# A change to a kernel

A Trainium2 kernel in raw Bass. Each change is traced through the code before it is run; then its result is given, and at the end why.

## The inputs

From the reference program:

~~~python
kernel_name = 'mk_gnn_preln_d4_gnn_r32_1e4fd7'
~~~

The reference program's inputs, by name, type and shape:

~~~text
x: float32 [3125, 256]
src: int32 [50000]
dst: int32 [50000]
edge_attr_64: float32 [50000, 64]
edge_weight: float32 [50000]
L1_gnn_Wq: float32 [256, 256]
L1_gnn_bq: float32 [256]
L1_gnn_Wk: float32 [256, 256]
L1_gnn_bk: float32 [256]
L1_gnn_Wv: float32 [256, 256]
L1_gnn_bv: float32 [256]
L1_gnn_We: float32 [256, 64]
L1_gnn_Wskip: float32 [256, 256]
L1_gnn_bskip: float32 [256]
L2_gnn_W0: float32 [256, 256]
L2_gnn_att_src0: float32 [1, 8, 32]
L2_gnn_att_dst0: float32 [1, 8, 32]
L2_gnn_b0: float32 [256]
L2_gnn_W1: float32 [64, 256]
L2_gnn_att_src1: float32 [1, 1, 64]
L2_gnn_att_dst1: float32 [1, 1, 64]
L2_gnn_b1: float32 [64]
L3_gnn_W: float32 [256, 256]
L3_gnn_W_e: float32 [64, 256]
L3_gnn_att_src: float32 [8, 32]
L3_gnn_att_dst: float32 [8, 32]
L3_gnn_att_edge: float32 [8, 32]
L3_gnn_bias: float32 [256]
L3_gnn_gamma: float32 [256]
L3_gnn_beta: float32 [256]
~~~

## The kernel

This version passes the check below. Parts that the changes do not touch are left out, as marked.

~~~python
from contextlib import ExitStack, contextmanager
import math
import numpy as np
import concourse.bass as bass
from concourse import mybir
F32 = mybir.dt.float32
I32 = mybir.dt.int32
BF16 = mybir.dt.bfloat16
ALU = mybir.AluOpType
ACT = mybir.ActivationFunctionType
AX = mybir.AxisListType
P = 125
N = 3125
ROWS = 128
NT = N // P
E = 50000
ET = E // P
D = 256
ED = 64
H = 8
C = D // H
ROT = 256
SLOT = 128
# ... lines 24 to 30 left out
UB = 2
GROUPS = 512
SCATTER_TILES = 8
LEVELS = 7
# ... lines 35 to 38 left out
    def __init__(self, eng, sem, base=0):
        self.eng, self.sem, self.base, self.n = eng, sem, base, 0
# ... lines 41 to 53 left out
        ph.sem = take
# ... lines 55 to 63 left out
def pool_wait(pool, sem, value):
    pool.wait_ge(sem, value)
    pool.nop(nofuse=True)
# ... lines 67 to 71 left out
        dv = ph.sem("c_dve")
# ... lines 73 to 87 left out
                c.then(dve.tensor_scalar(con["after"][:], con["iota"][:, 0:128], con["part"][:, 0:1], None, ALU.is_gt))
def rotation_list_phase(nc, con, w_e, src_e, dst_e, rlist, pay, pos, due, later):
    with phase(nc) as ph:
        sb = lambda n, s, d=F32: ph.enter_context(nc.sbuf_tensor(n, s, d))
        sem = lambda n: ph.sem(n)
        ident, after, ones = con["ident"], con["after"], con["ones"]
# ... lines 94 to 106 left out
        (loaded, padset, filled, dv, angles, waves, versions, offsets, counted, spread, needed, rowed) = (
            sem(f"l0_{n}") for n in ("loaded", "padset", "filled", "dve", "angles", "waves", "versions", "offsets",
                                     "counted", "spread", "needed", "rowed"))
# ... lines 110 to 227 left out
def rotation_phase(nc, con, rlist, MT, pay, pos, due):
    with phase(nc) as ph:
        sb = lambda n, s, d=F32: ph.enter_context(nc.sbuf_tensor(n, s, d))
        sem = lambda n: ph.sem(n)
        ident, after, iota, iota1, part = (con[k] for k in ("ident", "after", "iota", "iota1", "part"))
# ... lines 233 to 241 left out
        last = sb("r_last", [128, 2, UB, 256])
# ... lines 243 to 245 left out
        psum = lambda n, w=512: ph.enter_context(nc.psum_tensor(n, [128, w], F32))
# ... lines 247 to 250 left out
        dv = sem("r_dve")
        writes, rows, built, uset, zset, fset, fsub, vset, vcp, mset, applied, minit, tset = (
# ... lines 253 to 263 left out
        def count(eng):
# ... lines 265 to 269 left out
        with nc.Block() as block:
            @block.sync
            def _(sp):
                def load(i, p):
# ... lines 274 to 276 left out
                    row = (i * 2 + p) * UB * SLOT
# ... lines 278 to 319 left out
            def _(dve):
# ... lines 321 to 367 left out
                def add(m, u):
                    at = m * UB + u + 1
                    dve.wait_ge(mset, at)
                    dve.tensor_tensor(M[:], M[:], ps_m[:].rearrange("p (h c) -> p h c", h=2), ALU.add).then_inc(applied, 1)
                    dve.wait_ge(applied, at)
# ... lines 373 to 411 left out
            def _(act):
# ... lines 413 to 415 left out
                def body(i):
                    for p in range(2):
# ... lines 418 to 421 left out
                        for k in range(LEVELS):
                            parts = slice(1, 3) if k == 0 else slice(0, 1) if k == LEVELS - 1 else slice(0, 3, 2) if k == LEVELS - 2 else slice(0, 3)
# ... lines 424 to 503 left out
PAIR = 2
USED = (ET // PAIR + NT - 1) * PAIR
CH = 16
STEPS = USED
# ... lines 508 to 512 left out
G = 4
GP = G // PAIR
ROUND = 4
STAIRS = ROUND * GP
# ... lines 517 to 522 left out
RUN = 16
CHUNKS = STEPS // RUN
assert RUN * H == 128 and RUN == STAIRS * PAIR
HW = C + 1
MW = H * HW
RW = MW + H
LANE = RUN + 1
def graph_phase(nc, con, g, src2, dst2, dst_e, live, targets, lanes, flags, loads, a, w):
    with phase(nc) as ph:
        sb = lambda n, s, d=F32: ph.enter_context(nc.sbuf_tensor(n, s, d))
        sem = lambda n: ph.sem(n)
        ident, ones, part = con["ident"], con["ones"], con["part"]
        B = NT - 1
# ... lines 536 to 554 left out
        ps_t = ph.enter_context(nc.psum_tensor("g_pst", [128, 512], F32))
        ps_c = ph.enter_context(nc.psum_tensor("g_psc", [128, 512], F32))
        ps_x = [ph.enter_context(nc.psum_tensor(f"g_psx{a}", [128, 512], F32)) for a in range(3)]
        dv, iot, loaded, compared, counted, kset, gathered, turned = (
            sem(f"g_{n}") for n in ("dve", "iota", "loaded", "compared", "counted", "kset", "gathered", "turned"))
        lived, written, divided, brought = sem("g_lived"), sem("g_written"), sem("g_divided"), sem("g_brought")
        nearset, sideset, nextset, ended, laned, padded, flagged = sem("g_nearset"), sem("g_sideset"), sem("g_nextset"), sem("g_ended"), sem("g_laned"), sem("g_padded"), sem("g_flagged")
        with nc.Block() as block:
# ... lines 563 to 614 left out
            def _(dve):
# ... lines 616 to 680 left out
                for a in range(2):
                    now, prior = (sides[:, a, k:k + STEPS].rearrange("a (c s) -> a c s", s=RUN)[:, :, ::-1 if a else 1] for k in (1, 0))
# ... lines 683 to 686 left out
def dense_phase(nc, con, layer, X, acc, ntab, weight, width, bias, tables, base=None, settle=False, loads=()):
    U = 5
    with phase(nc) as ph:
        sb = lambda n, s, d=F32: ph.enter_context(nc.sbuf_tensor(f"d{layer}_{n}", s, d))
        sem = lambda n: ph.sem(f"d{layer}_{n}")
# ... lines 692 to 699 left out
        ps_t = [ph.enter_context(nc.psum_tensor(f"d{layer}_pst{b}", [128, 512], F32)) for b in range(2)]
        ps_o = [ph.enter_context(nc.psum_tensor(f"d{layer}_pso{b}", [128, 512 * banks], F32)) for b in range(3)]
        dv, spread, rooted, ready, hset, tset, tcopied, mmdone, evac = (
            sem(n) for n in ("dve", "spread", "rooted", "ready", "hset", "tset", "tcopied", "mmdone", "evac"))
# ... lines 704 to 706 left out
        with nc.Block() as block:
            @block.vector
            def _(dve):
# ... lines 710 to 715 left out
                with dve.Fori(0, NT) as n:
                    x = X[:, bass.ds(n, 1), :].rearrange("p a d -> p (a d)")
                    if settle:
                        m = acc[:, bass.ds(n, 1), 0:MW].rearrange("p a (h c) -> p (a h) c", h=H)[:, :, 0:C]
                        dve.tensor_tensor(m, m, inv[:, bass.ds(n, 1), :].rearrange("p a h -> p (a h)").unsqueeze(2).to_broadcast([P, H, C]), ALU.mult).then_inc(settled, 1)
# ... lines 721 to 724 left out
                dve.wait_ge(dv, NT)
# ... lines 726 to 737 left out
                def body(i):
                    for u in range(U):
# ... lines 740 to 747 left out
                        elif layer == 1:
                            dve.tensor_tensor(stage[:, u, :], o, bias[:], ALU.add).then_inc(evac, 1)
                            dve.wait_ge(evac, n + 1)
                            parts = lambda k: stage[:, u, k * D:(k + 1) * D].rearrange("p (h c) -> p h c", h=H)
                            dve.tensor_tensor(moved[:, u, :].rearrange("p (h c) -> p h c", h=H)[:, :, 0:C], parts(2), parts(1), ALU.subtract).then_inc(lined, 1)
                            dve.tensor_copy(ntab[:, bass.ds(n, 1), 0:D].rearrange("p a d -> p (a d)"), stage[:, u, 0:D]).then_inc(dv, 1)
                            dve.tensor_tensor(x, x, stage[:, u, 3 * D:4 * D], ALU.add).then_inc(dv, 1)
                        else:
# ... lines 756 to 758 left out
                            dve.tensor_copy(stage[:, u, MW:RW], o[:, D:D + H]).then_inc(lined, 1)
                            if layer == 2:
                                dve.wait_ge(lined, n + 1)
                                dve.tensor_tensor(ntab[:, bass.ds(n, 1), H:2 * H].rearrange("p a d -> p (a d)"), o[:, D + H:D + 2 * H],
                                                  stage[:, u, MW:RW], ALU.add).then_inc(slanted, 1)
# ... lines 764 to 770 left out
                if layer == 2:
                    dve.wait_ge(slanted, NT)
                    dve.scalar_tensor_tensor(ntab[:, :, H:2 * H], ntab[:, :, H:2 * H], 0.2, ntab[:, :, H:2 * H], ALU.mult, ALU.max).then_inc(slanted, 1)
            if layer:
                @block.gpsimd
                def _(pool):
                    if settle:
                        pool_wait(pool, settled, 2 * NT + 2)
                    pool.memset(acc[:], 0.0).then_inc(cleared, 1)
                    pool.wait_ge(cleared, 1)
            @block.scalar
            def _(act):
# ... lines 783 to 785 left out
                def body(i):
# ... lines 787 to 792 left out
                    for u in range(U):
                        n = i * U + u
                        act.wait_ge(tset, n + 1)
                        act.copy(ht[:, u], ps_t[u % 2][:, 0:2 * P].rearrange("p (a m) -> p a m", a=2)).then_inc(tcopied, 1)
# ... lines 797 to 824 left out
            if stores:
                @block.sync
                def _(sp):
                    for to, at in loads:
                        sp.dma_start(to, at).then_inc(brought, 16)
                    def body(i):
                        for u in range(U):
                            n = i * U + u
                            if layer == 1:
                                sp.wait_ge(lined, n + 1)
                                sp.dma_start(tables[0][bass.ds(n * P, P), 0:D], stage[:, u, D:2 * D]).then_inc(stored[u], 16)
                                sp.dma_start(tables[0][bass.ds(n * P, P), D:D + MW], moved[:, u, :]).then_inc(stored[u], 16)
# ... lines 837 to 840 left out
                    for u in range(U):
                        sp.wait_ge(stored[u], 16 * stores * (NT // U))
                    if loads:
                        sp.wait_ge(brought, 16 * len(loads))
def load_stairs(eng, g, at):
    return eng.value_load(g["stairs"][0:1, bass.ds(at, 1)], min_val=0, max_val=(1 << 24) - 1)
def behind(word, j):
    return (word >> FIELD_AT[j]) & ((1 << j.bit_length()) - 1)
def node_tiles(nc, word, b):
    first = word & 31
    tiles = [first + behind(word, j) if j else first for j in range(b * GP, b * GP + GP)]
    return [nc.s_assert_within(t, 0, NT - 1, skip_runtime_bounds_check_because="a count of NT - 1 borders") for t in tiles]
def load_attributes(nc, sp, i, b, word, attr, attr_t, done):
    first = (i * STAIRS - (word & 31)) * (PAIR * P)
    for v in range(GP):
        j = b * GP + v
        edge = first + j * PAIR * P if j == 0 else first + j * PAIR * P - behind(word, j) * (PAIR * P)
        edge = nc.s_assert_within(edge, 0, E - PAIR * P, skip_runtime_bounds_check_because="the staircase stays inside the edge tiles")
        sp.dma_start(attr[v], attr_t[:, bass.ds(edge, PAIR * P)]).then_inc(done, 16)
def load_borders(sp, borders, lane, flag, c, h, done):
    sp.dma_start(lane[:, h], borders[0][:, bass.ds(c, 1), :].rearrange("(o a) c x -> o a (c x)", o=1)).then_inc(done[h], 16)
    sp.dma_start(flag[:, h].rearrange("q a e -> q (a e)"), borders[1][:, bass.ds(c, 1), :].rearrange("q c x -> q (c x)")).then_inc(done[h], 16)
def blend_phase(nc, con, g, acc, queries, table, targets, attr_t, we, we3, edge_parts, borders):
    B = RUN // G
    LEAD = B + B // 2
    SHIFTED = (1, 3)
    SCALE = 1.0 / math.sqrt(C)
    WIDE = D + MW
    with phase(nc) as ph:
        sb = lambda n, s, d=F32: ph.enter_context(nc.sbuf_tensor(f"b_{n}", s, d))
        sem = lambda n: ph.sem(f"b_{n}")
        psum = lambda n, w: ph.enter_context(nc.psum_tensor(f"b_{n}", [128, w], F32))
        ident = con["ident"]
        istage = sb("istage", [ROWS, 2, RUN], I32)
        rows = sb("rows", [ROWS, 2, RUN, WIDE])
        places = sb("places", [P, 2, RUN * P], BF16)
        attr = sb("attr", [128, B, PAIR * P])
# ... lines 878 to 887 stand in the diff
        lane_ends = sb("lane_ends", [1, 2 * (H * LANE + 1)])
# ... lines 889 to 895 stand in the diff
        peak_t = ps_t[:, 0:P]
        most_e = ps_t[0:P, 0:128]
        ends_row = ps_t[0:1, 128:384]
        ends = ends_row.rearrange("a (k s h) -> a k h s", k=2, h=H)
        starts = ps_t[:, 384:386]
        factor = ps_t[0:P, 392:392 + H]
        staged, setup, broad, hot_ts, hotset, keyed, askset, copied, used, valued, multiplied, scored = (
            sem(n) for n in ("staged", "setup", "broad", "hot_t", "hot", "keyed", "askset", "copied", "used", "valued", "multiplied", "scored"))
# ... lines 904 to 910 stand in the diff
        loaded, laned, kept = ([sem(f"{n}{k}") for k in range(2)] for n in ("loaded", "laned", "kept"))
        def halves(eng, body):
            body(0, 0)
            body(1, 1)
            with eng.Fori(1, CHUNKS // 2 - 1) as i:
                body(i * 2, 0)
                body(i * 2 + 1, 1)
            body(CHUNKS - 2, 0)
            body(CHUNKS - 1, 1)
# ... lines 920 to 922 left out
        def known(c, n):
            return isinstance(c, int) and c < n
        def ends_at(c, n):
            return isinstance(c, int) and c >= n
        def block_at(c, h, k):
            e = c + k // B
            return None if known(e, 0) or ends_at(e, CHUNKS) else (e, (h + k // B) % 2, k % B)
        with nc.Block() as block:
            @block.gpsimd
# ... lines 932 to 942 stand in the diff
                                    pool.wait_ge(gathered[(1 - h) * B + k], (c - 1 - (1 - h)) * 8 * G + 16 * G)
                                pool.nop(nofuse=True)
                            stage(c + 1, 1 - h)
                        for u in range(G):
                            s = b * G + u
                            pool.indirect_dma_start(out=rows[:, h, s, :], out_offset=None, in_=table,
# ... lines 949 to 959 stand in the diff
                        keep(c - 2, h)
                        sp.wait_ge(broad, (c - 1) * B)
                        sp.wait_ge(peaked, c - 1)
                        sp.nop(nofuse=True)
                    sp.dma_start(places[:, h], targets[:, bass.ds(c * (RUN * P), RUN * P)].to_broadcast([P, RUN * P])).then_inc(loaded[h], 16)
                    load_borders(sp, borders, lane, flag, c, h, laned)
                    word = load_stairs(sp, g, c)
                    for b in range(B):
                        if not known(c, 1):
                            sp.wait_ge(parted, c * B + b - B + 1)
                            sp.nop(nofuse=True)
                        load_attributes(nc, sp, c, b, word, [attr[v * ED:(v + 1) * ED, b] for v in range(GP)], attr_t, attrset[b])
                halves(sp, body)
                for h in range(2):
                    keep(CHUNKS - 2 + h, h)
                for h in range(2):
                    sp.wait_ge(kept[h], 16 * (CHUNKS // 2))
            @block.scalar
            def _(act):
                def turn(c, h, b):
# ... lines 980 to 983 left out
                    if b >= 2 or not known(c, 1):
                        act.wait_ge(askset, (n - 1) * GP)
# ... lines 986 to 989 left out
                def spot(c, h, b):
                    n = c * B + b
                    if not known(c, 2):
                        act.wait_ge(summed, n - 2 * B + 1)
                    for u in range(G):
                        act.activation(hot[:, h, b * G + u, :], con["iota"][0:P, 0:P], ACT.Abs, scale=-1.0,
                                       bias=g["dstl"][:, bass.ds(n * G + u, 1)]).then_inc(distant, 1)
                    act.wait_ge(distant, (n + 1) * G)
                    x = hot[:, h, b * G:(b + 1) * G]
                    act.activation(x, x, ACT.Relu, scale=-1.0, bias=con["ones"][0:P, 0:1]).then_inc(hotset, 1)
                def ask(c, h, b, v):
                    n = c * B + b
                    if v == 0 and (b >= 2 or not known(c, 1)):
# ... lines 1003 to 1012 stand in the diff
                            act.wait_ge(gapped, c + 1)
                            act.activation(weight[:], gap[:], ACT.Exp, scale=SCALE).then_inc(weighed, 1)
                        if ahead:
                            turn(*ahead)
                        if here:
                            ask(*here, 1)
                        if b == B - 1 and chain:
                            act.wait_ge(fading, c + 2)
                            act.activation(fade[:, 1], fade[:, 0], ACT.Exp, scale=SCALE).then_inc(faded, 1)
                        if hence:
                            spot(*hence)
                act.wait_ge(setup, 2)
                turn(0, 0, 0)
                for b in range(LEAD - B):
# ... lines 1027 to 1033 stand in the diff
                    n = c * B + b
                    t = node_tiles(nc, word, b)[v]
                    if v == 0:
                        pe.wait_ge(hot_ts, n + 1)
                    if v or b or not known(c, 1):
                        pe.wait_ge(copied, n * GP + v)
                    q = queries[:, bass.ds(t, 1), :].rearrange("p a d -> p (a d)")
                    for w in range(PAIR):
                        mm = pe.matmul(ps_q[0:P, w * D:(w + 1) * D], hot_t[:, b % 2, v * PAIR + w, :], q, start=True, stop=True)
                    mm.then_inc(askset, 1)
                def keys(c, h, b):
                    n = c * B + b
                    added_here = b not in SHIFTED
                    pe.wait_ge(attrset[b], c * 16 * GP + 16 * GP)
# ... lines 1048 to 1052 left out
                    for w in range(PAIR):
                        for v in range(GP):
                            half = slice(v * ED, (v + 1) * ED)
                            mm = pe.matmul(to(v * PAIR + w), attr[half, b, w * P:(w + 1) * P], we[half], start=True, stop=not added_here)
                        for v in range(GP if added_here else 0):
# ... lines 1058 to 1060 left out
                def part(c, h, b):
                    n = c * B + b
                    if b or not known(c, 1):
                        pe.wait_ge(lifted, n)
                    for w in range(PAIR):
                        for v in range(GP):
                            half = slice(v * ED, (v + 1) * ED)
                            at = v * 512 + MW + w * H
                            mm = pe.matmul(ps_o[0:P, at:at + H], attr[half, b, w * P:(w + 1) * P], we3[half], start=True, stop=True)
                    mm.then_inc(parted, 1)
                def total(c, h, b):
                    n = c * B + b
                    pe.wait_ge(hotset, n + 1)
                    pe.wait_ge(mset, n + 1)
                    for u in range(G):
                        at = u // PAIR * 512
                        mm = pe.matmul(ps_o[0:P, at:at + MW], hot[:, h, b * G + u, :], rows[0:P, h, b * G + u, D:WIDE],
                                       start=u % PAIR == 0, stop=u % PAIR == PAIR - 1)
                    mm.then_inc(summed, 1)
                def body(c, h):
                    chain = not ends_at(c, CHUNKS - 1)
                    words = [None if ends_at(c + k, CHUNKS) else load_stairs(pe, g, c + k) for k in (1, 2)]
                    for b in range(B):
                        here = block_at(c, h, b + LEAD)
                        word = words[(b + LEAD) // B - 1]
                        if here:
                            ask(*here, 0, word)
                            keys(*here)
                        if b == B - 2 and chain:
                            pe.wait_ge(scored, (c + 2) * B)
                            pe.transpose(peak_t, score[:, 1 - h].rearrange("p s h -> p (s h)"), ident[0:P, 0:P]).then_inc(turned, 1)
                        if here:
                            ask(*here, 1, word)
                        if b == B - 1 and chain:
                            pe.wait_ge(begun, c + 2)
# ... lines 1096 to 1102 stand in the diff
                            total(c, h, b)
                        if b == B - 2 and chain:
                            pe.wait_ge(scanned, c + 2)
                            pe.transpose(ends_row[:, 0:128], head[:, P - 1:P], ident[:])
                            pe.transpose(ends_row[:, 128:256], tail[:, 0:1], ident[:]).then_inc(rowed, 1)
                        if b == B - 1 and chain:
                            pe.wait_ge(hotset, (c + 1) * B + 1)
                            pe.wait_ge(peaked, c + 2)
                            pe.matmul(factor, hot[0:1, 1 - h, 0, :], fade[:, 2], start=True, stop=True)
                            pe.transpose(most_e, most[:], ident[:]).then_inc(returned, 1)
                pe.wait_ge(setup, 2)
                word = load_stairs(pe, g, 0)
                for b in range(LEAD - B):
                    ask(0, 0, b, 0, word)
                    keys(0, 0, b)
                    ask(0, 0, b, 1, word)
# ... lines 1119 to 1121 left out
            def _(dve):
# ... lines 1123 to 1126 left out
                def offer(c, h, b):
# ... lines 1128 to 1133 left out
                    if b in SHIFTED:
# ... lines 1135 to 1138 left out
                        dve.wait_ge(copied, (n + 1) * GP)
                        dve.wait_ge(valued, shift_at(c, b))
                        dve.tensor_tensor(key, key, asked[:, b % 2], ALU.mult).then_inc(multiplied, 1)
                    else:
                        dve.wait_ge(copied, (n + 1) * GP)
                        dve.tensor_tensor(key, k.rearrange("p (u d) -> p u d", u=G), asked[:, b % 2], ALU.mult).then_inc(multiplied, 1)
                        dve.tensor_tensor(v, v, k.rearrange("p (u h c) -> p u h c", u=G, h=H), ALU.add).then_inc(used, 1)
                def judge(c, h, b):
                    n = c * B + b
# ... lines 1148 to 1160 stand in the diff
                        dve.wait_ge(valued, shift_at(c, b))
                    else:
# ... lines 1163 to 1197 stand in the diff
                            dve.wait_ge(turned, e + 1)
                            dve.wait_ge(laned[1 - h], (e - (1 - h)) * 16 + 32)
                            dve.tensor_tensor_scan(head[:], opens, peak_t, -BIG, ALU.add, ALU.max)
                            dve.tensor_tensor_scan(tail[:, ::-1], closes, peak_t[:, ::-1], -BIG, ALU.add, ALU.max).then_inc(scanned, 1)
                        if b == B - 1 and chain:
                            dve.wait_ge(colled, e + 1)
                            k.then(dve.tensor_copy(init[:], starts))
                            k.then(dve.tensor_tensor_scan(run[:], opens, peak_t, init[:, 0:1], ALU.add, ALU.max))
                            dve.wait_ge(faded, e + 1)
                            dve.tensor_scalar(fade[:, 2], fade[:, 1], -1.0, None, ALU.add).then_inc(factored, 1)
                            dve.wait_ge(factored, e + 1)
                            dve.tensor_tensor_scan(most[:, ::-1], closes, run[:, ::-1], init[:, 1:2], ALU.add, ALU.max).then_inc(peaked, 1)
                        if here:
                            offer(*here)
# ... lines 1212 to 1217 stand in the diff
                            if not known(e, 1):
                                dve.wait_ge(carried, e)
                            k.up(dve.tensor_copy(on[:, :, 0:1], lane_on[:, :, RUN:LANE]))
                            dve.wait_ge(rowed, e + 1)
                            k.up(dve.tensor_copy(on[:, :, 1:LANE], ends[:, 0]))
                            k.then(dve.tensor_copy(back[:, :, 0:RUN], ends[:, 1]))
# ... lines 1224 to 1229 left out
                            k.then(dve.tensor_tensor(fade[:, 0], on[:, :, 0], lane_back[:, :, 0], ALU.max))
                            k.then(dve.tensor_tensor(fade[:, 0], on[:, :, 0], fade[:, 0], ALU.subtract))
                            dve.tensor_scalar(fade[:, 0], fade[:, 0], -1200.0, None, ALU.max).then_inc(fading, 1)
                    if chain:
                        assert k.n == STEPS_OF, k.n
                dve.tensor_scalar(minus[:], con["part"][:, 0:1], -1.0, None, ALU.mult).then_inc(setup, 1)
                dve.memset(unit[:], 1.0).then_inc(setup, 1)
                s = Tally(dve, dv)
                s.up(dve.memset(fade[:], 0.0))
                s.up(dve.memset(lane_ends[:], -BIG))
# ... lines 1240 to 1252 stand in the diff
    mw = RW if own else MW
    B = RUN // G
    RING = 3
    LEAD = 2 * B
    assert CHUNKS % RING == 1
    with phase(nc) as ph:
        sb = lambda n, s, d=F32: ph.enter_context(nc.sbuf_tensor(f"t{layer}_{n}", s, d))
        sem = lambda n: ph.sem(f"t{layer}_{n}")
        psum = lambda n, w: ph.enter_context(nc.psum_tensor(f"t{layer}_{n}", [128, w], F32))
        ident = con["ident"]
        istage = sb("istage", [ROWS, RING, RUN], I32)
        rows = sb("rows", [ROWS, RING, RUN, RW])
        places = sb("places", [P, RING, RUN * P], BF16)
        minus, unit = sb("minus", [128, 1]), sb("unit", [1, 1])
        hot_t, hot = sb("hot_t", [P, 2, G, P]), sb("hot", [P, RING, RUN, P])
        score = sb("score", [P, RUN, H])
        parts = sb("parts", [P, RING, RUN, H]) if edge_parts is not None else None
        loop, peak = (sb("loop", [P, RUN, H]), sb("peak", [P, RUN, H])) if own else (None, score)
        gap = sb("gap", [P, 2 if own else 1, RUN, H])
        loopw = sb("loopw", [P, RUN, H]) if own else None
        head, tail = sb("head", [128, P]), sb("tail", [128, P])
        run, most = sb("run", [128, P]), sb("most", [128, P])
# ... lines 1275 to 1281 left out
        fade, held = sb("fade", [1, 3, H]), sb("held", [P, H])
        ps_s, ps_t, ps_m = psum("pss", 512), psum("pst", 512), psum("psm", 512)
        ps_o = [psum(f"pso{k}", 512 * GP) for k in range(2)]
# ... lines 1285 to 1290 left out
        factor = ps_t[0:P, 392:392 + H]
        weight = ps_m[0:P, 0:RUN * H].rearrange("p (s h) -> p s h", h=H)
        staged, setup, broad, hot_ts, expandset, distant, hotset = (
            sem(n) for n in ("staged", "setup", "broad", "hot_t", "expanded", "distant", "hot"))
# ... lines 1295 to 1297 left out
        mset, summed, added, dv, rescaled, begun, holding = (sem(n) for n in ("mset", "summed", "added", "dve", "rescaled", "begun", "holding"))
# ... lines 1299 to 1312 left out
        def known(c, n):
            return isinstance(c, int) and c < n
# ... lines 1315 to 1318 left out
        def block_at(c, r, i, k):
            e = later(c, r, i, k // B)
            return None if known(e[0], 0) or ends_at(e[0], CHUNKS) else (*e, k % B)
        with nc.Block() as block:
            @block.gpsimd
            def _(pool):
                def stage(c, r, i):
# ... lines 1326 to 1329 left out
                    pool.tensor_copy(istage[:, r], g["srcs"][:, bass.ds(c * RUN, RUN)]).then_inc(staged, 1)
                def body(c, r, i):
                    pool_wait(pool, staged, c + 1)
                    for b in range(B):
                        if not known(c, RING):
                            pool_wait(pool, summed, (c - RING) * B + b + 1)
# ... lines 1336 to 1344 left out
            def _(sp):
                def body(c, r, i):
# ... lines 1347 to 1349 left out
                    sp.dma_start(places[:, r], targets[:, bass.ds(c * (RUN * P), RUN * P)].to_broadcast([P, RUN * P])).then_inc(loaded[r], 16)
# ... lines 1351 to 1354 left out
                    if edge_parts is not None:
                        sp.dma_start(parts[:, r].rearrange("p s h -> p (s h)"), edge_parts[bass.ds(c, 1)].rearrange("a p x -> (a p) x")).then_inc(partset[r], 16)
                rounds(sp, body)
            @block.scalar
            def _(act):
# ... lines 1360 to 1369 left out
                def spot(c, r, i, b):
                    n = c * B + b
                    if not known(c, RING):
                        act.wait_ge(summed, n - RING * B + 1)
                    for u in range(G):
                        act.activation(hot[:, r, b * G + u, :], con["iota"][0:P, 0:P], ACT.Abs, scale=-1.0,
                                       bias=g["dstl"][:, bass.ds(n * G + u, 1)]).then_inc(distant, 1)
                    act.wait_ge(distant, (n + 1) * G)
                    x = hot[:, r, b * G:(b + 1) * G]
                    act.activation(x, x, ACT.Relu, scale=-1.0, bias=con["ones"][0:P, 0:1]).then_inc(hotset, 1)
                def body(c, r, i):
                    chain = not known(c, -1) and not ends_at(c, CHUNKS - 1)
                    for b in range(B):
                        ahead, hence = (block_at(c, r, i, b + k) for k in (LEAD + 1, 2))
                        if b == 2 and chain:
                            act.wait_ge(fading, c + 2)
                            act.activation(fade[:, 1], fade[:, 0], ACT.Exp).then_inc(faded, 1)
                        if ahead:
                            turn(*ahead)
                        if b == 3 and chain:
                            act.wait_ge(gapped, c + 2)
                            act.activation(weight, gap[:, 0], ACT.Exp).then_inc(weighed, 1)
                            if own:
                                act.activation(loopw[:], gap[:, 1], ACT.Exp).then_inc(weighed, 1)
# ... lines 1394 to 1399 left out
            def _(pe):
                def expand(c, r, i, b, word):
                    n = c * B + b
                    ts = node_tiles(nc, word, b)
# ... lines 1404 to 1410 left out
                def total(c, r, i, b):
                    n = c * B + b
                    pe.wait_ge(hotset, n + 1)
                    pe.wait_ge(mset, n + 1)
                    if own and b == 0:
                        pe.wait_ge(looped, c + 1)
                    if b >= 2 or not known(c, 1):
                        pe.wait_ge(added, (n - 1) * GP)
                    for u in range(G):
                        at = u // PAIR * 512
                        mm = pe.matmul(ps_o[b % 2][0:P, at:at + mw], hot[:, r, b * G + u, :], rows[0:P, r, b * G + u, 0:mw],
                                       start=u % PAIR == 0, stop=u % PAIR == PAIR - 1)
                    mm.then_inc(summed, 1)
                def body(c, r, i):
                    chain = not known(c, -1) and not ends_at(c, CHUNKS - 1)
                    fresh = not ends_at(c, CHUNKS - 2)
                    word = load_stairs(pe, g, c + 2) if fresh else None
                    for b in range(B):
# ... lines 1429 to 1431 left out
                        if chain and b == 1:
                            pe.wait_ge(scanned, c + 2)
                            pe.transpose(ends_row[:, 0:128], head[:, P - 1:P], ident[:])
                            pe.transpose(ends_row[:, 128:256], tail[:, 0:1], ident[:]).then_inc(rowed, 1)
# ... lines 1436 to 1439 left out
                        if chain and b == 3:
# ... lines 1441 to 1443 left out
                            pe.transpose(most_e, most[:], ident[:]).then_inc(returned, 1)
# ... lines 1445 to 1451 left out
            def _(dve):
                STEPS_OF = 9 + (2 if own else 1)
                BEGUN = 4
                def message(c, r, i, b):
                    v = rows[0:P, r, b * G:(b + 1) * G, 0:MW].rearrange("p u (h c) -> p u h c", h=H)
                    dve.tensor_tensor(v, v, weight[:, b * G:(b + 1) * G].unsqueeze(3).to_broadcast([P, G, H, HW]), ALU.mult).then_inc(mset, 1)
                def add(c, r, i, b, word):
                    n = c * B + b
                    ts = node_tiles(nc, word, b)
                    if b == 0:
                        dve.wait_ge(rescaled, c + 1)
                    dve.wait_ge(summed, n + 1)
                    for v in range(GP):
                        row = acc[:, bass.ds(ts[v], 1), 0:mw].rearrange("p a d -> p (a d)")
                        dve.tensor_tensor(row, row, ps_o[b % 2][0:P, v * 512:v * 512 + mw], ALU.add).then_inc(added, 1)
                        dve.wait_ge(added, n * GP + v + 1)
                def rate(c, r, i):
# ... lines 1469 to 1481 left out
                    if own:
                        k.then(leaky)
                        dve.tensor_tensor(peak[:], score[:], loop[:], ALU.max).then_inc(scored, 1)
# ... lines 1485 to 1487 left out
                def body(c, r, i):
# ... lines 1489 to 1493 left out
                    past = None if known(c, 1) else load_stairs(dve, g, c - 1)
                    now = None if known(c, 0) else load_stairs(dve, g, c)
                    for b in range(B):
                        last = block_at(c, r, i, b - 1)
# ... lines 1498 to 1504 left out
                        if chain and b == 3:
# ... lines 1506 to 1509 left out
                            dve.tensor_tensor(gap[:, 0], score[:], steps, ALU.subtract).then_inc(gapped, 1)
                            if not known(e, 1):
                                dve.wait_ge(rescaled, e)
                            dve.tensor_copy(held[:], factor).then_inc(holding, 1)
                        if last:
                            add(*last, past if b == 0 else now)
                        if b == 0 and not known(c, 0):
                            first = nc.s_assert_within(now & 31, 0, NT - 1, skip_runtime_bounds_check_because="a count of NT - 1 borders")
                            old = acc[:, bass.ds(first, 1), 0:MW].rearrange("p a (h c) -> p (a h) c", h=H)
                            dve.wait_ge(holding, c + 1)
                            dve.scalar_tensor_tensor(old, held[:].unsqueeze(2).to_broadcast([P, H, HW]), 1.0, old, ALU.add, ALU.mult).then_inc(rescaled, 1)
                        if chain and b == 0:
# ... lines 1522 to 1524 left out
                            dve.tensor_tensor_scan(tail[:, ::-1], closes, peak_t[:, ::-1], -BIG, ALU.add, ALU.max).then_inc(scanned, 1)
# ... lines 1526 to 1561 left out
                word = load_stairs(dve, g, CHUNKS - 1)
# ... lines 1563 to 1566 left out
        sb = lambda n, s, d=F32: ph.enter_context(nc.sbuf_tensor(f"e_{n}", s, d))
        sem = lambda n: ph.sem(f"e_{n}")
        h2, neg, zs = sb("h2", [P, U, D]), sb("neg", [P, U, D]), sb("zs", [P, U, D])
        ws, inv, alone = sb("ws", [P, NT, H]), sb("inv", [P, NT, H]), sb("alone", [P, NT, H])
        dv, low, powered, done = (sem(n) for n in ("dve", "low", "powered", "done"))
# ... lines 1572 to 1630 left out
        sb = lambda n, s, d=F32: ph.enter_context(nc.sbuf_tensor(f"f_{n}", s, d))
        sem = lambda n: ph.sem(f"f_{n}")
# ... lines 1633 to 1636 left out
        dv, spread, rooted, ready, normed, done, scaled = (sem(n) for n in ("dve", "spread", "rooted", "ready", "normed", "done", "scaled"))
# ... lines 1638 to 1698 left out
def program(nc, a, out):
    with ExitStack() as ctx:
        sb = lambda n, s, d=F32: ctx.enter_context(nc.sbuf_tensor(n, s, d))
# ... lines 1702 to 1722 left out
        acc = sb("acc", [P, NT, RW])
        g = {"srcs": sb("g_srcs", [ROWS, STEPS], I32), "dstl": sb("g_dstl", [P, STEPS]), "closing": sb("g_closing", [P, STEPS]),
             "stairs": sb("g_stairs", [1, WORDS], I32)}
        lanes = nc.dram_tensor("lanes", (2, CHUNKS * H * LANE), BF16, kind="Internal").ap()
        flags = nc.dram_tensor("flags", (128, CHUNKS * 2 * P), BF16, kind="Internal").ap()
        borders = (lanes.rearrange("a (c x) -> a c x", x=H * LANE), flags.rearrange("q (c x) -> q c x", x=2 * P))
# ... lines 1729 to 1731 left out
        edge_parts = nc.dram_tensor("edge_parts", (CHUNKS, P, RUN * H), F32, kind="Internal").ap()
# ... lines 1733 to 1755 left out
def kernel(**inp):
# ... lines 1757 to 1760 left out
    row = lambda x: x.reshape(1, -1)
# ... lines 1762 to 1783 left out
~~~

## The check

Each version is built for the chip and then run in the instruction-level simulator with its race detector on. The run must end, and the outputs must be finite and agree with the reference within bounds. A version can fail by a data race, a semaphore race, a deadlock, NaN or inf, wrong values, a read of memory that it has not written, or a refusal by the build. The simulator fills memory that was never written with NaN and refuses most reads of bytes that still belong to an earlier tile. The race detector takes semaphore waits and drains, with what follows from them, as order. Queue order serves between TensorE's matmuls and transposes, except in the row-tile case below; on another engine it does not order a compute instruction's write after an earlier compute instruction's read, whatever the distance. It also counts as data races, when nothing orders them, two engines on one PSUM bank and 32-partition quadrant, reads included; two matmuls from different row tiles of one tiling mode into one bank and quadrant; and two Pool instructions in which different Q7 cores both read or both write the same 16 partitions, the cores being counted from each operand's start partition. A wait on an engine's compute instruction covers its earlier compute instructions. Most reads of SBUF or PSUM bytes last written under another tensor's name are refused, padding included.

## Change 1, to the kernel above

~~~diff
--- before.py
+++ after.py
@@ -878,10 +878,11 @@
         minus, unit = sb("minus", [128, 1]), sb("unit", [1, 1])
         hot_t, hot = sb("hot_t", [P, 2, G, P]), sb("hot", [P, 2, RUN, P])
         asked = sb("asked", [P, 2, G, D])
-        score, gap, weight = sb("score", [P, 2, RUN, H]), sb("gap", [P, RUN, H]), sb("weight", [P, RUN, H])
+        score, gap = sb("score", [P, 2, RUN, H]), sb("gap", [P, RUN, H])
+        weight = gap
         parts = sb("parts", [P, 2, RUN, H])
         head, tail = sb("head", [128, P]), sb("tail", [128, P])
-        run, most = sb("run", [128, P]), sb("most", [128, P])
+        run, most = head, tail
         init = sb("init", [128, 2])
         lane, flag = sb("lane", [1, 2, 2, H * LANE], BF16), sb("flag", [128, 2, 2, P], BF16)
         on, back = sb("on", [1, H, LANE]), sb("back", [1, H, LANE])
@@ -889,7 +890,8 @@
         lane_on, lane_back = (lane_ends[:, a * H * LANE:(a + 1) * H * LANE].rearrange("o (h s) -> o h s", h=H) for a in range(2))
         lane_begins = lane_ends[:].rearrange("o (k x) -> o k x", k=2)[:, :, 0:H * LANE].rearrange("o k (h s) -> o k h s", h=H)[:, :, :, 0:RUN]
         begins = sb("begins", [1, 2, RUN, H])
-        fade = sb("fade", [1, 3, H])
+        fade, held = sb("fade", [1, 3, H]), sb("held", [P, H])
+        sums = sb("sums", [P, 2, GP, MW])
         ps_k = [psum(f"psk{b}", 512 * GP) for b in range(2)]
         ps_q, ps_t = psum("psq", 512), psum("pst", 512)
         ps_o = psum("pso", 512 * GP)
@@ -904,7 +906,8 @@
         turned, scanned, rowed, carried, begun, colled, peaked, returned, fading, faded, factored, gapped, weighed = (
             sem(n) for n in ("turned", "scanned", "rowed", "carried", "begun", "colled", "peaked", "returned", "fading", "faded",
                              "factored", "gapped", "weighed"))
-        distant, mset, summed, added, dv, rescaled = (sem(n) for n in ("distant", "mset", "summed", "added", "dve", "rescaled"))
+        distant, mset, summed, drained, added, dv, rescaled, holding = (
+            sem(n) for n in ("distant", "mset", "summed", "drained", "added", "dve", "rescaled", "holding"))
         gathered = [sem(f"gathered{k}") for k in range(2 * B)]
         parted, lifted = sem("parted"), sem("lifted")
         attrset = [sem(f"attrset{b}") for b in range(B)]
@@ -932,11 +935,30 @@
             def _(pool):
                 def stage(c, h):
                     pool.tensor_copy(istage[:, h], g["srcs"][:, bass.ds(c * RUN, RUN)]).then_inc(staged, 1)
+                def add(c, b, word):
+                    n = c * B + b
+                    ts = node_tiles(nc, word, b)
+                    if b == 0:
+                        first = nc.s_assert_within(word & 31, 0, NT - 1, skip_runtime_bounds_check_because="a count of NT - 1 borders")
+                        old = acc[:, bass.ds(first, 1), 0:MW].rearrange("p a (h c) -> p (a h) c", h=H)
+                        pool_wait(pool, holding, c + 1)
+                        if not known(c, 1):
+                            pool_wait(pool, added, n * GP)
+                        pool.tensor_tensor(old, old, held[:].unsqueeze(2).to_broadcast([P, H, HW]), ALU.mult).then_inc(rescaled, 1)
+                        pool_wait(pool, rescaled, c + 1)
+                    pool_wait(pool, drained, n + 1)
+                    for v in range(GP):
+                        row = acc[:, bass.ds(ts[v], 1), 0:MW].rearrange("p a d -> p (a d)")
+                        if v or b or not known(c, 1):
+                            pool_wait(pool, added, n * GP + v)
+                        pool.tensor_tensor(row, row, sums[:, b % 2, v], ALU.add).then_inc(added, 1)
                 def body(c, h):
+                    old = None if known(c, 2) else load_stairs(pool, g, c - 2)
                     pool_wait(pool, staged, c + 1)
                     for b in range(B):
                         if not known(c, 2):
-                            pool_wait(pool, summed, (c - 2) * B + b + 1)
+                            add(c - 2, b, old)
+                            pool.nop(nofuse=True)
                         if b == B - 1 and not ends_at(c, CHUNKS - 1):
                             if not known(c, 1):
                                 for k in range(B):
@@ -949,11 +971,15 @@
                                                     in_offset=bass.IndirectOffsetOnAxis(ap=istage[:, h, s:s + 1], axis=0)).then_inc(gathered[h * B + b], 16)
                 stage(0, 0)
                 halves(pool, body)
+                for c in (CHUNKS - 2, CHUNKS - 1):
+                    word = load_stairs(pool, g, c)
+                    for b in range(B):
+                        add(c, b, word)
             @block.sync
             def _(sp):
                 def keep(c, h):
-                    sp.wait_ge(parted, (c + 1) * B)
                     sp.wait_ge(lifted, (c + 1) * B)
+                    sp.nop(nofuse=True)
                     sp.dma_start(edge_parts[bass.ds(c, 1)].rearrange("a p x -> (a p) x"), parts[:, h].rearrange("p s h -> p (s h)")).then_inc(kept[h], 16)
                 def body(c, h):
                     if not known(c, 2):
@@ -1003,10 +1029,27 @@
                         act.wait_ge(multiplied, n - 1)
                     act.wait_ge(askset, n * GP + v + 1)
                     act.copy(asked[:, b % 2, v * PAIR:(v + 1) * PAIR].rearrange("p u d -> p (u d)"), ps_q[0:P, :]).then_inc(copied, 1)
+                def lift(c, h, b):
+                    n = c * B + b
+                    act.wait_ge(parted, n + 1)
+                    if b == 0 and not known(c, 2):
+                        act.wait_ge(kept[h], (c - h) * 8)
+                    at = ps_o[0:P, :].rearrange("p (v x) -> p v x", v=GP)[:, :, MW:MW + PAIR * H]
+                    act.copy(parts[:, h, b * G:(b + 1) * G].rearrange("p (v w) h -> p v (w h)", v=GP), at).then_inc(lifted, 1)
+                def drain(c, b):
+                    n = c * B + b
+                    act.wait_ge(summed, n + 1)
+                    if b >= 2 or not known(c, 1):
+                        act.wait_ge(added, (n - 1) * GP)
+                    act.copy(sums[:, b % 2], ps_o[0:P, :].rearrange("p (v x) -> p v x", v=GP)[:, :, 0:MW]).then_inc(drained, 1)
                 def body(c, h):
                     chain = not ends_at(c, CHUNKS - 1)
                     for b in range(B):
-                        here, ahead, hence = (block_at(c, h, b + k) for k in (LEAD, LEAD + 1, 1))
+                        here, ahead, hence, last, kept_back = (block_at(c, h, b + k) for k in (LEAD, LEAD + 1, 1, -1, LEAD - 1))
+                        if last:
+                            drain(last[0], last[2])
+                        if kept_back:
+                            lift(*kept_back)
                         if here:
                             ask(*here, 0)
                         if b == 0 and not known(c, 0):
@@ -1027,7 +1070,10 @@
                     ask(0, 0, b, 0)
                     turn(0, 0, b + 1)
                     ask(0, 0, b, 1)
+                    if b < LEAD - B - 1:
+                        lift(0, 0, b)
                 spans(act, body)
+                drain(CHUNKS - 1, B - 1)
             @block.tensor
             def _(pe):
                 def ask(c, h, b, v, word):
@@ -1096,7 +1142,7 @@
                             pe.matmul(starts[:, 0:1], begins[:, 0].rearrange("a s h -> a (s h)"), unit[:], start=True, stop=True)
                             pe.matmul(starts[:, 1:2], begins[:, 1].rearrange("a s h -> a (s h)"), unit[:], start=True, stop=True).then_inc(colled, 1)
                         if not known(c, 0) and (b or not known(c, 1)):
-                            pe.wait_ge(added, (c * B + b) * GP)
+                            pe.wait_ge(drained, c * B + b)
                         if here:
                             part(*here)
                         if not known(c, 0):
@@ -1148,13 +1194,6 @@
                     dve.wait_ge(multiplied, n + 1)
                     products = rows[0:P, h, b * G:(b + 1) * G, 0:D].rearrange("p u (h c) -> p u h c", h=H)
                     dve.tensor_reduce(score[:, h, b * G:(b + 1) * G, :], products, AX.X, ALU.add).then_inc(scored, 1)
-                def lift(c, h, b):
-                    n = c * B + b
-                    dve.wait_ge(parted, n + 1)
-                    if b == 0 and not known(c, 2):
-                        dve.wait_ge(kept[h], (c - h) * 8)
-                    at = ps_o[0:P, :].rearrange("p (v x) -> p v x", v=GP)[:, :, MW:MW + PAIR * H]
-                    dve.tensor_copy(parts[:, h, b * G:(b + 1) * G].rearrange("p (v w) h -> p v (w h)", v=GP), at).then_inc(lifted, 1)
                 def message(c, h, b):
                     n = c * B + b
                     if b in SHIFTED:
@@ -1163,35 +1202,15 @@
                         dve.wait_ge(used, n + 1)
                     v = rows[0:P, h, b * G:(b + 1) * G, D:].rearrange("p u (h c) -> p u h c", h=H)
                     dve.tensor_tensor(v, v, weight[:, b * G:(b + 1) * G].unsqueeze(3).to_broadcast([P, G, H, HW]), ALU.mult).then_inc(mset, 1)
-                def add(c, h, b, word):
-                    n = c * B + b
-                    ts = node_tiles(nc, word, b)
-                    if b == 0:
-                        dve.wait_ge(rescaled, c + 1)
-                    dve.wait_ge(summed, n + 1)
-                    for v in range(GP):
-                        row = acc[:, bass.ds(ts[v], 1), 0:MW].rearrange("p a d -> p (a d)")
-                        dve.tensor_tensor(row, row, ps_o[0:P, v * 512:v * 512 + MW], ALU.add).then_inc(added, 1)
-                        dve.wait_ge(added, n * GP + v + 1)
                 def body(c, h):
                     chain = not ends_at(c, CHUNKS - 1)
                     e = c + 1
                     k = Tally(dve, dv, e * STEPS_OF + BEGUN)
                     opens, closes = flag[:, 1 - h, 0], flag[:, 1 - h, 1]
-                    past = None if known(c, 1) else load_stairs(dve, g, c - 1)
-                    now = None if known(c, 0) else load_stairs(dve, g, c)
                     for b in range(B):
-                        here, kept_back, last = (block_at(c, h, b + x) for x in (LEAD, LEAD - 1, -1))
-                        if last:
-                            add(*last, past if b == 0 else now)
-                        if kept_back:
-                            lift(*kept_back)
+                        here = block_at(c, h, b + LEAD)
                         if not known(c, 0):
                             if b == 0:
-                                first = nc.s_assert_within(now & 31, 0, NT - 1, skip_runtime_bounds_check_because="a count of NT - 1 borders")
-                                old = acc[:, bass.ds(first, 1), 0:MW].rearrange("p a (h c) -> p (a h) c", h=H)
-                                dve.wait_ge(returned, c + 1)
-                                dve.scalar_tensor_tensor(old, factor.unsqueeze(2).to_broadcast([P, H, HW]), 1.0, old, ALU.add, ALU.mult).then_inc(rescaled, 1)
                                 dve.wait_ge(weighed, c + 1)
                             message(c, h, b)
                         if b == B - 2 and chain:
@@ -1212,6 +1231,9 @@
                         if b == B - 1 and chain:
                             dve.wait_ge(returned, e + 1)
                             dve.tensor_tensor(gap[:], score[:, 1 - h], most_e.rearrange("p (s h) -> p s h", h=H), ALU.subtract).then_inc(gapped, 1)
+                            if not known(e, 1):
+                                dve.wait_ge(rescaled, e)
+                            dve.tensor_scalar(held[:], factor, 1.0, None, ALU.add).then_inc(holding, 1)
                         if here:
                             judge(*here)
                         if b == B - 2 and chain:
@@ -1240,13 +1262,9 @@
                 s.up(dve.memset(back[:], -BIG))
                 s.then(dve.memset(on[:], -BIG))
                 for b in range(LEAD - B):
-                    if b:
-                        lift(0, 0, b - 1)
                     offer(0, 0, b)
                     judge(0, 0, b)
                 spans(dve, body)
-                word = load_stairs(dve, g, CHUNKS - 1)
-                add(CHUNKS - 1, (CHUNKS - 1) % 2, B - 1, word)
 def attend_phase(nc, con, g, layer, acc, ntab, table, targets, borders, edge_parts=None):
     own = layer == 2
     nw = 2 * H if own else H
~~~

### Trace

1. Hunks in order.
   - 878: `weight = gap`; `run, most = head, tail`.
   - 889: new `held` [P,8] and `sums` [P,2,GP,MW] (GP=2, MW=264, so 4224 bytes).
   - 904: new semaphores `drained`, `holding`.
   - 932, 949: Pool gets `add` and the rescale of `acc`, run for chunk c-2 inside body c, plus a tail for the last two chunks. `keep` drops its `parted` wait.
   - 1003, 1027: ACT gets `lift` (ps_o columns 264:280 to `parts`) and `drain` (ps_o columns 0:264 to `sums`), called in body order drain, lift, ask.
   - 1096: PE waits `drained` in place of `added`.
   - 1148 to 1240: DVE loses `lift`, `add`, the rescale and the last add; it gains the `held` write.

2. Constants. ET=400 and NT=25, so USED=(200+24)*2=448, CHUNKS=28, B=4, LEAD=6. Block number n=4c+b runs from 0 to 111.

3. `weight = gap`. ACT runs `act.activation(weight[:], gap[:], ACT.Exp...)` in place, then `message` reads it after `weighed`. Can DVE's next gap write at b=3 overtake message(c,3)'s read? DVE first waits `returned, e + 1`. PE issues that transpose after total(c,3), which waited `mset, n + 1`. The write is therefore ordered after the message. Closed.

4. `run, most = head, tail`. head and tail are read by the PE transposes that end in `rowed`. DVE waits `rowed, e + 1` at the end of b=2, before `run` is written at b=3. The scan into tail is read by `pe.transpose(most_e, ...)`, whose `returned` DVE waits for before the next body's scans; PE waited `peaked` first, so the read of run is covered too. Closed for the printed lines; 1224 to 1229 are left out.

5. `sums` slots. n%2 equals b%2 because B is even. drain(n) waits `added, (n - 1) * GP`, which is both adds of block n-2, the slot's previous owner. Pool's add(n) waits `drained, n + 1`. Every byte of the slot is written by ACT before Pool reads it. The operands are SBUF only, which suits Pool, since the Trainium skill's PSUM page bars GpSimd from PSUM; `factor` is moved out by DVE into `held`. ACT may read PSUM.

6. Rescale order. Chunk 0: Pool waits `holding` 1, rescales, waits `rescaled` 1, then adds. Chunk 5: it waits `holding` 6 and `added` 40 (all of chunks 0 to 4). Each add waits for the one before it through `added, n * GP + v`. The held overwrite for e waits `rescaled, e`, i.e. Pool's read for chunk e-1. All operands start at partition 0, so each core stays on its own partitions.

7. Does Pool's lag deadlock? In body c=5, DVE at b=3 waits `rescaled` 6, which needs Pool body 7, b=0. That needs add(4,3), hence drain(4,3) in ACT body 5, b=0, and gathers of chunk 6 issued after adds of chunk 4. drain(5,2) in ACT b=3 needs `added` for block (5,0), which Pool reaches after `holding` 6 (DVE body 4) and drained (5,0) in ACT body 5, b=1. No step needs DVE body 5, b=3. The gather for block (6,3), offered at DVE body 5, b=1, follows add(4,3), whose drain ran at ACT b=0. No cycle appears.

8. `factor` moved earlier in DVE: held is read from ps_t before `judge(*here)`. The next write of ps_t by PE waits `scored`, reached by later judges; for the last chain body (c=26) `scored` 112 comes from DVE body 26, b=1, after the body 25 read. Closed.

9. `keep` without `parted`: `lifted` at (c+1)*B already implies each `parted`, as lift waits `parted, n + 1`. Closed.

10. ps_o, steady state, iteration n (middle trip n=20). PE at iteration 19 runs part(25) and total(19). ACT at iteration 20 runs drain(19), waiting `summed` 20, so total(19) is over; then lift(25). PE at iteration 20 waits `drained` 20, then part(26) waits `lifted` 26, which is lift(25). total(20) follows it on PE. So PE's writes come after both ACT reads.

11. ps_o where part stops. `here` is None once b+LEAD reaches chunk 28: at c=26, b=2, since (2+6)//4=2. `kept_back` there is k=7, giving chunk 27, block 3, n=111, so ACT still runs lift(111). What holds PE's total at n=106 behind that lift? The lines are `pe.wait_ge(drained, c * B + b)` with value 106, then no `part`, then total's `hotset` 107 and `mset` 107.
   - `drained` reaches 106 on drain(26,1), which ACT issues just before lift(111); it does not cover a later instruction.
   - `hotset` 107 comes from spot(26,2), issued in ACT iteration b=1 through `hence`, also earlier than the lift.
   - `mset` 107 comes from DVE's message(26,2), which waits `weighed` 27 (ACT at b=0) and, as b=2 is not in SHIFTED, `used`, which DVE itself raised. Neither follows the lift.
   - PE's other wait ahead of `total` in that iteration, `scored, (c + 2) * B`=112, comes from judge of block 111 in DVE b=1; it needs `copied` from ACT's b=1.

12. Before the change, lift stood on DVE ahead of `message(c, h, b)`, so `mset` covered it. With lift on ACT that cover is gone, and the only waits on `lifted` are in `part` and in `keep`.

13. The two accesses: lift(111) has ACT reading ps_o[0:125] at columns 264:280 of both banks; total(106) has PE writing columns 0:264 of both banks on the same quadrants. Disjoint columns do not help: the Trainium skill's PSUM page makes the hazard bank by quadrant, reads by ScalarE against TensorE writes included. At the next iteration, n=107, kept_back is None, so the fault sits at this one boundary.

14. Remaining places. ACT's final `drain(CHUNKS - 1, B - 1)` waits `summed` 112 and `added` 222, and Pool's tail adds consume it; no deadlock. The sbuf growth is about 2.7 KiB and the total cannot be formed. The prologue's lift(0,0,0) takes its order from `parted`; the PE lines beside it are left out.

15. Weighing: buffers, counts and rescale hold. Step 11 leaves an ACT read and a PE write of the same PSUM banks with no wait between them, on every schedule as far as order goes. The race detector is expected to report it near the end of this phase; nothing earlier was found to fail.

Verdict before the run: it fails with a data race (chance of passing: 7 in 100).

### Result

The version failed with a data race.

~~~text
PsumBankConflict: PSUM bank conflict (core 0): PE WRITE(b_pso) and the earlier Activation READ(b_pso) both use PSUM bank 6, partitions 0-31, and nothing orders them: the earlier instruction is Activation instruction #1935 and engine PE is only synchronized with Activation instructions through #1934.
Prior Instruction I-5848 : ACT TensorCopy wait:S[b_parted]>=112 out=[dt.float32@b_parts_set+224:[[256, 125], [1, 32]]] in=[dt.float32@b_pso_set+264:[[1024, 125], [512, 2], [1, 16]]]  update:S[b_lifted]++1
Current Instruction I-7382 :  PE Matmult wait:S[b_mset]>=107 out=[dt.float32@b_pso_set:[[1024, 125], [1, 264]]] in=[dt.float32@b_rows_set+4416:[[16640, 125], [1, 264]], dt.float32@b_hot_set+1000:[[4000, 125], [1, 125]]] start_tensor_calc=True stop_tensor_calc=False tile_size=(128, 128) tile_position=(0, 0) 
~~~

## Trying a fix

Step 11 found this fault. The message's Activation read at `b_pso`+264, waiting `parted` 112, is lift(111); its PE write, waiting `mset` 107, is total(106), first matmul. Synchronization through Activation #1934 stops just before read #1935. Once `part` ends, the repair must make PE wait for `lifted` 112 before `total`.

~~~diff
--- before.py
+++ after.py
@@ -1146,4 +1146,6 @@
                         if here:
                             part(*here)
+                        else:
+                            pe.wait_ge(lifted, CHUNKS * B)
                         if not known(c, 0):
                             total(c, h, b)
~~~

From block 106 on, `total` follows `lifted` 112, so lift(111) has finished reading both banks. No cycle appears: that lift needs `parted` 112, raised in PE iteration 105, and its preceding drain needs `summed` 106, also from iteration 105. The count is reached exactly and stays valid for later blocks. Remaining risks are the space total and the final Pool add, which no Pool wait follows; `dense_phase` also ends on an unwaited DVE update. Chance of passing: 87 in 100.

The patched version passed the check.

The run confirms that waiting for `lifted` 112 clears the conflict and that no deadlock or space refusal follows; the patched version was not run on a chip. The patch cures the fault and keeps the whole change. It gives up only the overlap of block 106's `total` with the last `lift`; from block 107 on the count is already reached. The printed code shows no other place to mend. The pass also answers, for the check, the forecast's worry about the last Pool add.

## Why change 1 failed

PSUM is kept apart by bank and quadrant, not by address, reads included, as the Trainium skill's PSUM page states. Before the change `lift` preceded `message` on DVE, so `mset` covered it. A chip would be exposed too: the same page reports an error status and mostly wrong data for colliding readers. Whether the two accesses overlap in time on a given run was not measured.

The trace in hindsight. The forecast was right, and steps 11 to 13 decided it. Step 14 has one number wrong: "`added` 222". The final drain has n=111, so it waits for (111 - 1) * 2 = 220; its conclusion for the tail is unaffected. The patched version's pass bears out, for the check, the conclusions on Pool's lag (step 7) and on the early `factor` read (step 8), and settles space, which step 14 left open. Lines 1224 to 1229 (step 4) and the prologue's PE lines (step 14) were left open as unprinted; the pass clears them for the check only.

To carry over. When an evacuation of a PSUM bank moves to another engine, list every wait that covered it through its old engine's queue, and re-trace the last iterations, where the guarded code that carries its wait is skipped.
